# A change to a kernel

A Trainium2 kernel in raw Bass. Each change is traced through the code before it is run; then its result is given, and at the end why.

## The inputs

From the reference program:

~~~python
kernel_name = 'mk_perceiver_d1_seqx_r2_47e76e'
~~~

The reference program's inputs, by name, type and shape:

~~~text
x: float32 [8, 64, 512]
ctx_1024: float32 [8, 1601, 512]
L0_xattn_W_Q: float32 [512, 512]
L0_xattn_b_Q: float32 [512]
L0_xattn_W_K: float32 [512, 512]
L0_xattn_b_K: float32 [512]
L0_xattn_W_V: float32 [512, 512]
L0_xattn_b_V: float32 [512]
L0_xattn_W_O: float32 [512, 512]
L0_xattn_b_O: float32 [512]
L0_attn_Wq: float32 [512, 512]
L0_attn_Wk: float32 [512, 512]
L0_attn_Wv: float32 [512, 512]
L0_attn_lq1: float32 [16]
L0_attn_lq2: float32 [16]
L0_attn_lk1: float32 [16]
L0_attn_lk2: float32 [16]
L0_attn_Wo: float32 [512, 512]
L0_attn_bo: float32 [512]
L0_attn_ln1_g: float32 [512]
L0_attn_ln1_b: float32 [512]
L0_attn_ln2_g: float32 [512]
L0_attn_ln2_b: float32 [512]
L0_attn_W1: float32 [2048, 512]
L0_attn_b1: float32 [2048]
L0_attn_W2: float32 [512, 2048]
L0_attn_b2: float32 [512]
L0_ffn_gate_weight: float32 [32, 512]
L0_ffn_e_score_correction_bias: float32 [32]
L0_ffn_experts_gate_up: float32 [32, 512, 512]
L0_ffn_experts_down: float32 [32, 512, 256]
L0_ffn_shared_gate_w: float32 [512, 512]
L0_ffn_shared_up_w: float32 [512, 512]
L0_ffn_shared_down_w: float32 [512, 512]
~~~

## The kernel

This version passes the check below. Parts that the changes do not touch are left out, as marked.

~~~python
from contextlib import ExitStack
import numpy as np
import concourse.bass as bass
from concourse import mybir
F32 = mybir.dt.float32
F32R = mybir.dt.float32r
ALU = mybir.AluOpType
ACT = mybir.ActivationFunctionType
AX = mybir.AxisListType
P = 128
B, L, D = 8, 64, 512
S = 1601
T = B * L
TT = T // P
KD = D // P
EPS = 1e-5
# ... lines 17 to 43 left out
def queries_and_cross_attention(nc, a, keep):
    ident, ones, wkv_hi, wkv_lo, bk, bv, oT = (keep[n] for n in ("ident", "ones", "wkv_hi", "wkv_lo", "bk", "bv", "oT"))
    wkv_raw, c_hi, c_lo, c_raw, slab, x1, q, k, v, att, att2, small = (
        keep[n] for n in ("wkv_raw", "c_hi", "c_lo", "c_raw", "slab", "x1", "q", "k", "v", "att", "att2", "small"))
    signals = []
    with ExitStack() as ctx:
        def sb(name, shape, dt=F32):
            return ctx.enter_context(nc.sbuf_tensor(name, shape, dt))
        def sem(name):
            signals.append(nc.alloc_semaphore(name))
            return signals[-1]
# ... lines 55 to 61 left out
        size = 4 * KD * D
# ... lines 63 to 81 left out
        ps = ctx.enter_context(nc.psum_tensor("ps_x", [P, 8, 512], F32))
# ... lines 83 to 96 left out
        n_step, n_std_done, inv_step, h_done = sem("t_n_step"), sem("t_n_std_done"), sem("t_inv_step"), sem("t_h_done")
# ... lines 98 to 116 left out
        qx_loaded, qw_loaded, ident_loaded, bq_loaded, bk_loaded, bv_loaded = (
            sem(f"q_{n}_loaded") for n in ("x", "w", "ident", "bq", "bk", "bv"))
        wkv_loaded = [sem(f"q_wkv_loaded{i}") for i in range(2)]
        ones_done, zeros_done, bqs_done = sem("q_ones_done"), sem("q_zeros_done"), sem("q_bqs_done")
        q_step, q_std_done, xn_done, tr_full = sem("q_step"), sem("q_std_done"), sem("q_xn_done"), sem("q_tr_full")
# ... lines 122 to 138 left out
        def _(sp):
# ... lines 140 to 192 left out
            sp.dma_start(ident[:], a["identity"]).then_inc(ident_loaded, 16)
# ... lines 194 to 229 left out
        def _(pool):
            def split(b, c):
# ... lines 232 to 236 left out
                nc.gpsimd.tensor_tensor(c_lo[:, :, chunk(c)], c_raw[:, :, chunk(c)], f32(c_hi[:, :, chunk(c)]),
                                        ALU.subtract).then_inc(split_done, 1)
# ... lines 239 to 252 left out
            def weights(t):
# ... lines 254 to 259 left out
                nc.gpsimd.tensor_tensor(att2[:], w0, w1, ALU.subtract).then_inc(att2_done, 1)
# ... lines 261 to 310 left out
        def _(pe):
# ... lines 312 to 366 left out
            def sums(b, h, g):
                if g == 0:
                    pe.wait_ge(sc_kept, b * 16 + (8 * h + 8))
                else:
# ... lines 371 to 373 left out
                    if tile_in(b) is not None and h == 1:
# ... lines 375 to 379 left out
            def turn(b, h, g, t):
# ... lines 381 to 387 left out
                for st in tiles(t):
                    r = rows(st)
                    for j in range(2):
                        c = 256 * (st % 2) + P * j
                        ins = nc.tensor.transpose(ps[0:r, 6 + n % 2, c:c + P], prob[:, 2 * g + j, P * st:P * st + r], ident[:])
# ... lines 393 to 424 left out
            def turn_h(t):
                pe.wait_ge(h_done, t + 1)
                pe.wait_ge(rsb_done, 4 * (2 * t + 2) + 2)
                for g in range(KD):
                    ins = nc.tensor.transpose(ps[:, AUX, P * g:P * g + P], h_in[:, P * g:P * g + P], ident[:])
# ... lines 430 to 438 left out
            def unit(b, h, last):
# ... lines 440 to 447 left out
                for g in range(2):
                    for t in range(NV):
# ... lines 450 to 460 left out
                        if new is not None and (g, t) == (0, 4):
# ... lines 462 to 465 left out
                        if new is not None and (g, t) == (1, 4):
# ... lines 467 to 470 left out
                        if new is not None and (g, t) == (1, 6) and h == 0:
                            project(new, 0)
                weigh(b, h, 1, NV - 1)
            for n in range(8):
                for half in range(2):
                    keys(0, 0, n, half)
                if n == 1:
                    pe.wait_ge(ident_loaded, 16)
                    for k in range(KD):
                        for t in range(TT):
                            if k == 0:
                                pe.wait_ge(xn_done, t + 1)
                            ins = nc.tensor.transpose(ps[:, 4 + k, P * t:P * t + P], xn[:, t, P * k:P * k + P], ident[:])
                        ins.then_inc(tr_full, 1)
# ... lines 485 to 497 left out
        def _(act):
# ... lines 499 to 513 left out
            def inverses(b, h, g):
                act.wait_ge(inv_done, b * 4 + (2 * h + g + 1))
                for j in range(2):
                    nc.scalar.activation(diag[:, g, j], ident[:], ACT.Copy, scale=rinv[:, 2 * g + j:2 * g + j + 1]
# ... lines 518 to 528 left out
            def std_first(t):
                act.wait_ge(n_step, 5 * t + 5)
                nc.scalar.activation(small["std2"][:, :, t:t + 1], small["var2"][:, :, t:t + 1], ACT.Sqrt).then_inc(n_std_done, 1)
            def root(t):
                act.wait_ge(ms_step, 3 * t + 2)
                nc.scalar.activation(small["rms"][:], small["mse"][:], ACT.Sqrt).then_inc(rms_done, 1)
# ... lines 535 to 555 left out
            def unit(b, h, last):
                nb, nh = (b, 1) if h == 0 else (b + 1, 0)
                new, old = tile_in(b), tile_at(b)
                if h == 0 and old is not None:
                    value(old)
                if h == 1 and new is not None:
                    query_key(new, 0)
                for v in range(NV):
                    values(b, h, v)
                    if v == 2 and h == 1 and old is not None:
# ... lines 566 to 571 left out
                for g in range(2):
                    for t in range(NV):
# ... lines 574 to 583 left out
                        if new is not None and h == 0 and (g, t) == (1, 0):
# ... lines 585 to 587 left out
                        if new is not None and h == 0 and (g, t) == (1, 5):
                            turned_h(new)
                        if new is not None and h == 1 and (g, t) == (0, 5):
# ... lines 591 to 594 left out
            nc.scalar.activation(q_std[:], ones[:, 0:TT], ACT.Sqrt)
# ... lines 596 to 602 left out
            nc.scalar.activation(q_std[:], q_veps[:], ACT.Sqrt).then_inc(q_std_done, 1)
# ... lines 604 to 608 left out
            for m in range(KD):
                act.wait_ge(tr_full, m + 1)
# ... lines 611 to 625 left out
        def _(dve):
            def keys(b, h, n):
                c, m = n // 2, n % 2
                dve.wait_ge(k_hi_done, b * 16 + (8 * h + n + 1))
                nc.vector.scalar_tensor_tensor(kT_lo[:, m, chunk(c)], ps[:, n % KEY_BANKS, 0:CW], bk[:, 2 * h + m:2 * h + m + 1],
                                               f32(kT_hi[:, m, chunk(c)]), ALU.add, ALU.subtract).then_inc(k_lo_done, 1)
            def values(b, h, v):
                w, r = len(tiles(v)), rows(2 * v)
                dve.wait_ge(v_hi_done, b * 14 + (7 * h + v + 1))
                nc.vector.tensor_tensor(vv[0:r, 2 * v:2 * v + w, :, 1].rearrange("p a j c -> p (a j) c"),
                                        ps[0:r, V_BANK[v], 0:256 * w].rearrange("p (a c) -> p a c", c=64),
                                        f32(vv[0:r, 2 * v:2 * v + w, :, 0].rearrange("p a j c -> p (a j) c")),
                                        ALU.subtract).then_inc(v_lo_done, 1)
# ... lines 639 to 651 left out
            def sums(b, h, g):
                dve.wait_ge(exp_done, b * 8 + (4 * h + 2 * g + 2))
                nc.vector.reciprocal(rinv[:, 2 * g:2 * g + 2], psums[:, 2 * g:2 * g + 2]).then_inc(inv_done, 1)
            def turned(b, h, g, t):
# ... lines 656 to 658 left out
                nc.vector.tensor_tensor(pT[0:r, n % 2, 0:w, :, 1].rearrange("p a j c -> p (a j) c"),
                                        ps[0:r, 6 + n % 2, 0:256 * w].rearrange("p (a c) -> p a c", c=P),
                                        f32(pT[0:r, n % 2, 0:w, :, 0].rearrange("p a j c -> p (a j) c")),
                                        ALU.subtract).then_inc(pT_lo_done, 1)
# ... lines 663 to 677 left out
            def tile_sum(t):
# ... lines 679 to 682 left out
                nc.vector.bn_stats(small["stats"][:], x1[:]).then_inc(n_step, 1)
            def tile_variance(t):
                mv, var2, rvar = small["mv"], small["var2"], small["rvar"]
                dve.wait_ge(n_step, 5 * t + 1)
                nc.vector.bn_aggr(mv[:, t], small["stats"][:]).then_inc(n_step, 1)
                dve.wait_ge(n_step, 5 * t + 2)
                nc.vector.tensor_scalar(var2[:, 0, t:t + 1], mv[:, t, 1:2], EPS, None, ALU.add).then_inc(n_step, 1)
                dve.wait_ge(n_step, 5 * t + 3)
                nc.vector.reciprocal(rvar[:], var2[:, 0, t:t + 1]).then_inc(n_step, 1)
                dve.wait_ge(n_step, 5 * t + 4)
                nc.vector.tensor_scalar(var2[:, 1, t:t + 1], mv[:, t, 1:2], rvar[:], EPS, ALU.mult, ALU.add).then_inc(n_step, 1)
            def tile_normed(t):
                mv, rstd2, rboth = small["mv"], small["rstd2"], small["rboth"]
                dve.wait_ge(n_std_done, t + 1)
                nc.vector.reciprocal(rstd2[:, :, t:t + 1], small["std2"][:, :, t:t + 1]).then_inc(inv_step, 1)
# ... lines 698 to 702 left out
                nc.vector.tensor_scalar(h_in, x1[:], mv[:, t, 0:1], rboth[:], ALU.subtract, ALU.mult).then_inc(h_done, 1)
# ... lines 704 to 719 left out
            def less_max(t):
# ... lines 721 to 724 left out
                nc.vector.scalar_tensor_tensor(rows_, rows_, FMAX, small["cmax"][:].unsqueeze(2).to_broadcast([P, 2 * H2, 2 * H2]),
                                               ALU.min, ALU.subtract).then_inc(soft_step, 1)
            def row_sum(t):
# ... lines 728 to 730 left out
                nc.vector.reciprocal(small["rinv"][:], small["rsum"][:]).then_inc(rsum_step, 1)
                dve.wait_ge(rsum_step, 3 * t + 2)
                nc.vector.tensor_scalar(small["rlam"][:], small["rinv"][:, H2:], small["lam"][:], None, ALU.mult).then_inc(rsum_step, 1)
            def mean_square(t):
# ... lines 735 to 738 left out
                nc.vector.tensor_scalar(small["mse"][:], small["ms"][:], c / (2 * D2), c * EPS, ALU.mult, ALU.add).then_inc(ms_step, 1)
            def root(t):
                dve.wait_ge(rms_done, t + 1)
                nc.vector.reciprocal(small["rrms"][:], small["rms"][:]).then_inc(ms_step, 1)
            def behind_values(b, h, v):
# ... lines 744 to 749 left out
                if t is None:
# ... lines 751 to 762 left out
            def behind_turn(b, h, g, s):
                t = tile_in(b)
                if t is not None and h == 0:
# ... lines 766 to 774 left out
                if t is None:
# ... lines 776 to 787 left out
                else:
                    if n in (1, 2, 4, 6, 8, 9):
                        reduce(t, 18 + (1, 2, 4, 6, 8, 9).index(n))
# ... lines 791 to 799 left out
            def lam_value():
                dve.wait_ge(lexp_done, 1)
                nc.vector.tensor_tensor(small["ldif"][:], small["lexp"][:, 0:1], small["lexp"][:, 1:2], ALU.subtract).then_inc(lam_step, 1)
# ... lines 803 to 837 left out
            nc.vector.tensor_tensor(wkv_lo[:, :, 0:D], wkv_raw[:, :, 0:D], f32(wkv_hi[:, :, 0:D]), ALU.subtract).then_inc(wkv_lo_done, 1)
            dve.wait_ge(split_hi, 1)
            nc.vector.tensor_tensor(c_lo[:, :, chunk(0)], c_raw[:, :, chunk(0)], f32(c_hi[:, :, chunk(0)]), ALU.subtract).then_inc(split_done, 1)
            dve.wait_ge(qx_loaded, 16)
            for t in range(TT):
                ins = nc.vector.bn_stats(q_stats[:, t], xn[:, t])
            ins.then_inc(q_step, 1)
            dve.wait_ge(q_step, 1)
            for t in range(TT):
                ins = nc.vector.bn_aggr(q_mv[:, t], q_stats[:, t])
            ins.then_inc(q_step, 1)
            dve.wait_ge(q_step, 2)
            nc.vector.tensor_scalar(q_veps[:], q_mv[:, :, 1], EPS, None, ALU.add).then_inc(q_step, 1)
            dve.wait_ge(q_std_done, 1)
            nc.vector.reciprocal(q_rstd[:], q_std[:]).then_inc(q_step, 1)
            dve.wait_ge(q_step, 4)
            for t in range(TT):
                nc.vector.tensor_scalar(xn[:, t], xn[:, t], q_mv[:, t, 0:1], q_rstd[:, t:t + 1], ALU.subtract,
# ... lines 856 to 862 left out
            nc.vector.scalar_tensor_tensor(wq_lo[:], wq_raw[:], scale, f32(wq_hi[:]), ALU.mult, ALU.subtract).then_inc(wq_lo_done, 1)
            for m in range(KD):
                dve.wait_ge(xT_hi_done, m + 1)
                nc.vector.tensor_tensor(xnT_lo[:, m], ps[:, 4 + m], f32(xnT_hi[:, m]), ALU.subtract).then_inc(xT_lo_done, 1)
# ... lines 867 to 869 left out
            for j in range(2):
                nc.vector.memset(sel[:, j, 64 - 64 * j:128 - 64 * j], 0.0)
                nc.vector.tensor_tensor(sel[:, j, 64 * j:64 * j + 64], ident[:, 0:64], ident[:, 64:128], ALU.add)
# ... lines 873 to 875 left out
            for G in range(KD):
                dve.wait_ge(q_hi_done, G + 1)
                nc.vector.scalar_tensor_tensor(q_lo[:, G], ps[:, 4 + G], bqs[:, G:G + 1], f32(q_hi[:, G]), ALU.add,
                                               ALU.subtract).then_inc(q_lo_done, 1)
            dve.wait_ge(wkv_hi_done, 2)
            nc.vector.tensor_tensor(wkv_lo[:, :, D:], wkv_raw[:, :, D:], f32(wkv_hi[:, :, D:]), ALU.subtract).then_inc(wkv_lo_done, 1)
# ... lines 882 to 886 left out
            add_halves(B - 1, 1, 1)
# ... lines 888 to 919 stand in the diff
    w_loaded, x_loaded, tiles_loaded = keep["w_loaded"], keep["x_loaded"], keep["tiles_loaded"]
# ... lines 921 to 923 left out
    HT = TT - 1
# ... lines 925 to 927 left out
    with ExitStack() as ctx:
        def sb(name, shape, dt=F32):
            return ctx.enter_context(nc.sbuf_tensor(name, shape, dt))
        def sem(name):
            signals.append(nc.alloc_semaphore(name))
            return signals[-1]
# ... lines 934 to 937 left out
        cvar, cstd, crstd = (sb(f"h_{n}", [P, TT]) for n in ("cvar", "cstd", "crstd"))
# ... lines 939 to 945 left out
        ps = ctx.enter_context(nc.psum_tensor("ps_h", [P, 8, 512], F32))
        UP = 5
        OUT_BANK, DOWN_BANK, ON_BANK, CN_BANK = (7, 0, 1, 0), (7, 1, 7, 1), (5, 6, 4, 2), (2, 3, 4, 3)
        stats, mv, var2, std2, rstd2, rvar, rboth = (small[n] for n in ("stats", "mv", "var2", "std2", "rstd2", "rvar", "rboth"))
# ... lines 950 to 953 left out
        o, sq, on = k.rearrange("p a b -> p (a b)"), v.rearrange("p a b -> p (a b)"), q.rearrange("p a b -> p (a b)")
# ... lines 955 to 960 stand in the diff
        prod_done, vprod_done, red_done = sem("h_prod_done"), sem("h_vprod_done"), sem("h_red_done")
# ... lines 962 to 967 left out
        down_full, skip_done, x2_done = sem("h_down_full"), sem("h_skip_done"), sem("h_x2_done")
# ... lines 969 to 971 left out
        def x1_of(t):
            return x1_in[:, t] if t < HT else x1[:]
# ... lines 974 to 994 left out
        def _(sp):
# ... lines 996 to 1001 left out
        def _(pool):
            def product(n):
                if n not in by_pool:
                    return
                m = by_pool.index(n)
# ... lines 1007 to 1015 left out
            def skip(t):
                pool.wait_ge(conn_done, t + 1)
                pool.wait_ge(skip_biased, t + 1)
                nc.gpsimd.tensor_tensor(xt[:, t], x1_of(t), y[:, t], ALU.add).then_inc(skip_done, 1)
# ... lines 1020 to 1023 left out
            for t in range(HT):
                y_bias(t)
            for t in range(HT):
                skip_bias(t)
            for n in range(NQ):
                product(n)
                if n == NQ // 2:
                    y_bias(HT)
                    skip_bias(HT)
            for t in range(HT):
# ... lines 1034 to 1040 left out
            nc.gpsimd.tensor_tensor(att2[:], w01[:, 0], w01[:, 1], ALU.subtract).then_inc(att2_done, 1)
# ... lines 1042 to 1048 left out
            skip(HT)
        @block.scalar
        def _(act):
# ... lines 1052 to 1060 left out
            def std_second(t):
                act.wait_ge(c_step, 3 * t + 3)
                nc.scalar.activation(cstd[:, t:t + 1], cvar[:, t:t + 1], ACT.Sqrt).then_inc(c_std_done, 1)
# ... lines 1064 to 1078 left out
            for t in range(HT):
                turned_o(t)
            act.wait_ge(n_step, 5)
            nc.scalar.activation(std2[:, :, HT:], var2[:, :, HT:], ACT.Sqrt).then_inc(n_std_done, 1)
# ... lines 1083 to 1090 left out
            nc.scalar.copy(v.rearrange("p d h -> p h d"), ps[:, 4].rearrange("p (h d) -> p h d", h=H2)).then_inc(qkv_done, 1)
            act.wait_ge(c_loaded, 32)
# ... lines 1093 to 1099 stand in the diff
                    turned_c(1)
                if n == 12:
# ... lines 1102 to 1105 left out
                if n == 28:
                    act.wait_ge(ms_step, 2)
                    nc.scalar.activation(rms[:], mse[:], ACT.Sqrt).then_inc(rms_done, 1)
# ... lines 1109 to 1116 left out
        def _(dve):
            def reduce(n):
                what, i = kind(n)
                out, width = (att, 4 * H2) if what == "qk" else (o, 4 * D2)
                if n in by_pool:
                    m = by_pool.index(n)
                    summed = prod[:, m % NP]
                    dve.wait_ge(prod_done, m + 1)
                else:
                    m = by_vector.index(n)
# ... lines 1127 to 1134 left out
            def normed_once(t):
                if t == HT:
                    dve.wait_ge(r_step, 2)
                nc.vector.tensor_scalar(y[:, t], x1_of(t), mv[:, t, 0:1], rstd2[:, 0, t:t + 1], ALU.subtract, ALU.mult).then_inc(y_done, 1)
            def connect(t):
# ... lines 1140 to 1143 left out
                nc.vector.bn_stats(cstats[:, t], y[:, t]).then_inc(c_step, 1)
                dve.wait_ge(c_step, 3 * t + 1)
                nc.vector.bn_aggr(cmv[:, t], cstats[:, t]).then_inc(c_step, 1)
                dve.wait_ge(c_step, 3 * t + 2)
                nc.vector.tensor_scalar(cvar[:, t:t + 1], cmv[:, t, 1:2], EPS, None, ALU.add).then_inc(c_step, 1)
            def connection_normed(t):
                dve.wait_ge(c_std_done, t + 1)
                nc.vector.reciprocal(crstd[:, t:t + 1], cstd[:, t:t + 1]).then_inc(cr_done, 1)
# ... lines 1152 to 1154 left out
                nc.vector.tensor_scalar(cn[:, t % 2], y[:, t], cmv[:, t, 0:1], crstd[:, t:t + 1], ALU.subtract, ALU.mult).then_inc(cn_done, 1)
            def second_skip(t):
# ... lines 1157 to 1162 stand in the diff
            dve.wait_ge(x1_biased, 1)
            dve.wait_ge(x1_full, 1)
            nc.vector.tensor_tensor(x1[:], ps[:, 0], x1[:], ALU.add).then_inc(x1_done, 1)
            dve.wait_ge(x1_done, 1)
            nc.vector.bn_stats(stats[:], x1[:]).then_inc(n_step, 1)
            dve.wait_ge(n_step, 1)
            nc.vector.bn_aggr(mv[:, HT], stats[:]).then_inc(n_step, 1)
            dve.wait_ge(n_step, 2)
            nc.vector.tensor_scalar(var2[:, 0, HT:], mv[:, HT, 1:2], EPS, None, ALU.add).then_inc(n_step, 1)
            dve.wait_ge(n_step, 3)
            nc.vector.reciprocal(rvar[:], var2[:, 0, HT:]).then_inc(n_step, 1)
            dve.wait_ge(n_step, 4)
            nc.vector.tensor_scalar(var2[:, 1, HT:], mv[:, HT, 1:2], rvar[:], EPS, ALU.mult, ALU.add).then_inc(n_step, 1)
            dve.wait_ge(n_std_done, 1)
            nc.vector.reciprocal(rstd2[:, :, HT:], std2[:, :, HT:]).then_inc(r_step, 1)
            dve.wait_ge(r_step, 1)
            nc.vector.tensor_tensor(rboth[:], rstd2[:, 0, HT:], rstd2[:, 1, HT:], ALU.mult).then_inc(r_step, 1)
            dve.wait_ge(r_step, 2)
            nc.vector.tensor_scalar(h, x1[:], mv[:, HT, 0:1], rboth[:], ALU.subtract, ALU.mult).then_inc(h_done, 1)
            connect(0)
            normed_once(HT)
# ... lines 1184 to 1203 left out
            nc.vector.scalar_tensor_tensor(rows_, rows_, FMAX, cmax[:].unsqueeze(2).to_broadcast([P, 2 * H2, 2 * H2]), ALU.min,
                                           ALU.subtract).then_inc(soft_step, 1)
# ... lines 1206 to 1209 left out
            nc.vector.reciprocal(rinv[:], rsum[:]).then_inc(rsum_step, 1)
# ... lines 1211 to 1218 left out
            nc.vector.tensor_scalar(mse[:], ms[:], c / (2 * D2), c * EPS, ALU.mult, ALU.add).then_inc(ms_step, 1)
            second_skip(0)
            dve.wait_ge(rms_done, 1)
            nc.vector.reciprocal(rrms[:], rms[:]).then_inc(ms_step, 1)
# ... lines 1223 to 1230 stand in the diff
                if t < 2:
                    pe.wait_ge(tiles_loaded, 32)
# ... lines 1233 to 1235 left out
                src = on_in[:, t] if t < 2 else on
                for g in range(KD):
                    ins = nc.tensor.transpose(ps[:, ON_BANK[t], P * g:P * g + P], src[:, P * g:P * g + P], ident[:])
# ... lines 1239 to 1257 left out
            def turn_c(t):
# ... lines 1259 to 1262 left out
                for g in range(KD):
                    ins = nc.tensor.transpose(ps[:, CN_BANK[t], P * g:P * g + P], cn[:, t % 2, P * g:P * g + P], ident[:])
# ... lines 1265 to 1280 left out
            def down(n):
                t, f = n // FT, n % FT
                bank = ps[:, DOWN_BANK[t]]
                if f == 0:
                    if t < 2:
                        pe.wait_ge(conn_done, 2 * t + 1)
                    else:
                        pe.wait_ge(x2_done, t - 1)
# ... lines 1289 to 1303 left out
            for g in range(KD):
                ins = nc.tensor.transpose(ps[:, 1, P * g:P * g + P], h[:, P * g:P * g + P], ident[:])
# ... lines 1306 to 1330 left out
def route_and_experts(nc, a, keep):
    ident, ones, x2 = keep["ident"], keep["ones"], keep["x"]
    AHEAD = U
    WG, WE = KD * 2 * I, KD * 2 * I + (I // P) * D
    assert NBLK <= P
    with ExitStack() as ctx:
        def sb(name, shape, dt=F32):
# ... lines 1338 to 1343 stand in the diff
        gu_hi_2 = nc.sbuf_base - 4 * KD * 2 * I
        assert 4 * T * 4 <= 4 * KD * 2 * I
# ... lines 1346 to 1352 left out
        row_in = sb("e_row_in", [P, U], mybir.dt.uint32)
# ... lines 1354 to 1360 stand in the diff
        hid, hT = (mix2[:, U * I * n:U * I * (n + 1)].rearrange("p (u d) -> p u d", u=U) for n in range(2))
# ... lines 1362 to 1364 left out
        mT = mix2[:, 0:KD * T].rearrange("p (k n) -> p k n", k=KD)
        assert 2 * WE == U * (D + 2 * I) == 3 * TT * D and KD * T <= 2 * U * I
        zero = sb("e_zero", [P, TT + 1, D])
        dump, undump, dump_row = sb("e_dump", [P, 1]), sb("e_undump", [P, 1]), sb("e_dump_row", [P, 1], mybir.dt.uint32)
# ... lines 1369 to 1375 stand in the diff
        ggt, geq, gcum, gsel = (sb(f"r_{n}", [P, TT, NG]) for n in ("ggt", "geq", "gcum", "gsel"))
        gleft = sb("r_gleft", [P, TT])
        masked, etop = sb("r_masked", [P, TT, E]), sb("r_etop", [P, TT, 8])
        egt, eeq, ecum, esel = (sb(f"r_{n}", [P, TT, E]) for n in ("egt", "eeq", "ecum", "esel"))
# ... lines 1380 to 1386 left out
        s_sg, s_t1 = (nc.alloc_sbuf_tensor_at(f"r_{n}", [P, 2, T], F32, offset=gu_hi_2 + 8 * T * i) for i, n in enumerate(("sg", "t1")))
        s_hid = sb("r_hid", [P, 2, 2, T])
        ps = ctx.enter_context(nc.psum_tensor("ps_e", [P, 8, 512], F32))
        INFO, XT, GU, HT, DN = range(5)
# ... lines 1391 to 1407 left out
        xm_done, tr_full, m_done = sem("r_xm_done"), sem("r_tr_full"), [sem(f"r_m_done{i}") for i in range(2)]
        logit_full, score_done = sem("r_logit_full"), sem("r_score_done")
        step, sel_done, rank_full = sem("r_step"), sem("r_sel_done"), sem("r_rank_full")
# ... lines 1411 to 1417 stand in the diff
        def dn(s):
# ... lines 1419 to 1435 left out
        def _(sp):
# ... lines 1437 to 1448 left out
            sp.dma_start(bias[:], a["e_bias"].partition_broadcast(P)).then_inc(b_loaded, 16)
# ... lines 1450 to 1456 stand in the diff
            sp.dma_start(a["acc1"].rearrange("(t p) d -> p t d", p=P), zero[:]).then_inc(acc_begun, 16)
# ... lines 1458 to 1462 left out
            sp.wait_ge(x2_done, TT)
            sp.dma_start(a["acc0"][0:T].rearrange("(t p) d -> p t d", p=P), x2[:]).then_inc(acc_begun, 16)
# ... lines 1465 to 1484 left out
        def _(pool):
# ... lines 1486 to 1497 left out
            def split_low(i, r):
                wait_turn(pool, gu_hi_done, nth(i, r, plus=1))
                nc.gpsimd.tensor_tensor(gu_lo[:, r % U, 3], gu_raw[:, r % U, 3], f32(gu_hi[:, r % 3, 3]), ALU.subtract).then_inc(gu_lo3_done, 1)
            nc.gpsimd.memset(zero[:], 0.0).then_inc(zero_done, 1)
            pool.wait_ge(xm_stored, 16)
            for r in range(AHEAD):
                gather(0, r)
                if r >= AHEAD - 2:
                    split_low(0, r + 2 - AHEAD)
# ... lines 1507 to 1513 left out
            with pool.Fori(0, turns(pool)) as i:
                for r in range(U):
                    gather(i, r + AHEAD)
                    split_low(i, r + 2)
                    scatter(i, r)
        @block.vector
# ... lines 1520 to 1526 stand in the diff
            dve.wait_ge(b_loaded, 64)
# ... lines 1528 to 1531 left out
            def pick_slots(i, r):
# ... lines 1533 to 1537 left out
                nc.vector.tensor_tensor(rel[:, b], place[:, bass.ds(e, 1)].squeeze(1),
                                        slot[:, bass.ds(j + (P + NBLK), 1)].to_broadcast([P, TT]), ALU.subtract).then_inc(rel_done, 1)
# ... lines 1540 to 1543 left out
            def split_low(i, r):
                dve.wait_ge(gu_hi_done, nth(i, r, plus=1))
                nc.vector.tensor_tensor(gu_lo[:, r % U, 0:3], gu_raw[:, r % U, 0:3], f32(gu_hi[:, r % 3, 0:3]), ALU.subtract).then_inc(gu_lo_done, 1)
            def turned_low(i, r):
                dve.wait_ge(xT_hi_done, nth(i, r, plus=1))
                nc.vector.tensor_tensor(xT_lo[:, r % 2], ps[:, XT], f32(xT_hi[:, r % 2]), ALU.subtract).then_inc(xT_lo_done, 1)
# ... lines 1550 to 1572 left out
            def link(ins):
                steps[0] += 1
                ins.then_inc(step, 1)
                dve.wait_ge(step, steps[0])
            def first(n, values, top, gt, eq, cum, left, sel, width):
                for t in range(TT):
                    ins = nc.vector.max(top[:, t], values[:, t])
                link(ins)
                level = top[:, :, n - 1:n].to_broadcast([P, TT, width])
# ... lines 1582 to 1588 left out
                link(nc.vector.tensor_tensor(eq[:], eq[:], cum[:], ALU.mult))
                link(nc.vector.tensor_tensor(sel[:], gt[:], eq[:], ALU.add))
# ... lines 1591 to 1599 stand in the diff
            first(TOPKG, gmax, gtop, ggt, geq, gcum, gleft, gsel, NG)
            link(nc.vector.tensor_tensor(masked[:].rearrange("p t (g s) -> p (t g) s", g=NG), sfc[:].rearrange("p t (g s) -> p (t g) s", g=NG),
# ... lines 1602 to 1607 left out
            link(nc.vector.reciprocal(winv[:], wsum[:]))
# ... lines 1609 to 1618 left out
            nc.vector.tensor_tensor(told[:, :, :, 4], weight[:], f32(told[:, :, :, 3]), ALU.subtract)
# ... lines 1620 to 1626 left out
            link(nc.vector.tensor_tensor(base[:], cblk[:], nblk[:], ALU.subtract))
# ... lines 1628 to 1633 left out
            nc.vector.tensor_scalar(spread[:], ident[:], owns[:], float(E - 1), ALU.mult, ALU.min).then_inc(spread_done, 1)
# ... lines 1635 to 1641 left out
            shared_hidden(0)
            shared_hidden(1)
            for r in range(AHEAD):
                if r + 1 < AHEAD:
                    pick_slots(0, r + 1)
# ... lines 1647 to 1654 stand in the diff
                nc.vector.tensor_tensor(x2[:, t], ps[:, 4 + t], x2[:, t], ALU.add).then_inc(x2_done, 1)
                if t in (1, 2):
                    turned_low(0, t - 1)
            pick_slots(0, AHEAD)
            hidden(0, 0)
            with dve.Fori(0, turns(dve)) as i:
                for r in range(U):
                    rows_in(i, r + AHEAD)
                    split_low(i, r + 2)
                    turned_low(i, r + 2)
                    pick_slots(i, r + AHEAD + 1)
# ... lines 1666 to 1670 left out
        def _(act):
            def turned(i, r):
# ... lines 1673 to 1675 left out
                nc.scalar.copy(xT_hi[:, r % 2], ps[:, XT]).then_inc(xT_hi_done, 1)
# ... lines 1677 to 1681 left out
            def gates(i, r):
                act.wait_ge(gu_full, nth(i, r, plus=1))
                nc.scalar.activation(sg[:, r % U], ps[:, GU, 0:I], ACT.Sigmoid).then_inc(sg_done, 1)
# ... lines 1685 to 1691 stand in the diff
            act.wait_ge(logit_full, 1)
            nc.scalar.activation(score[:].rearrange("p t e -> p (t e)"), ps[:, 0, 0:TT * E], ACT.Sigmoid).then_inc(score_done, 1)
            for n in range(4):
# ... lines 1695 to 1701 stand in the diff
                split_high(0, r)
            turned(0, 0)
# ... lines 1704 to 1716 left out
        def _(pe):
            def look_up(i, r):
                b = r % U
                pe.wait_ge(pick_done, nth(i, r, plus=1))
                if not isinstance(i, int) or r:
                    pe.wait_ge(info_done, nth(i, r))
                for t in range(TT):
                    ins = nc.tensor.matmul(ps[:, INFO, 0:NF], pick[:, r % 2, t], facts[:, b, t], start=(t == 0), stop=(t == TT - 1))
                ins.then_inc(info_full, 1)
            def turn(i, r):
# ... lines 1727 to 1730 left out
                for g in range(KD):
                    ins = nc.tensor.transpose(ps[:, XT, P * g:P * g + P], xg[:, b, P * g:P * g + P], ident[:])
                ins.then_inc(xT_full, 1)
            def gate_up(i, r):
# ... lines 1735 to 1738 left out
                for g in range(KD):
                    c = slice(P * g, P * g + P)
                    ins = mm3(nc, ps[:, GU], xT_hi[:, r % 2, c], xT_lo[:, r % 2, c], gu_hi[:, r % 3, g], gu_lo[:, b, g],
                              g == 0, g == KD - 1)
                ins.then_inc(gu_full, 1)
            def turn_hidden(i, r):
                b = r % U
                pe.wait_ge(hid_done, nth(i, r, plus=1))
                for m in range(I // P):
                    ins = nc.tensor.transpose(ps[:, HT, P * m:P * m + P], hid[:, b, P * m:P * m + P], ident[:])
# ... lines 1749 to 1755 left out
                ins.then_inc(dn_full, 1)
            def shared_up(n, u):
# ... lines 1758 to 1768 stand in the diff
                pe.wait_ge(s_hid_done, 4)
                for n in range(4):
                    s, m = n // 2, n % 2
# ... lines 1772 to 1782 stand in the diff
            for t in range(TT):
                for g in range(KD):
                    ins = nc.tensor.matmul(ps[:, 0, E * t:E * t + E], mT[:, g, P * t:P * t + P], gate[:, g], start=(g == 0), stop=(g == KD - 1))
# ... lines 1786 to 1791 stand in the diff
                nc.tensor.matmul(ps[:, 1, 0:E], ones[:], esel[:, t], start=(t == 0), stop=(t == TT - 1))
            for t in range(TT):
                c = slice(E * (t + 1), E * (t + 2))
                for u in range(t):
# ... lines 1796 to 1809 stand in the diff
            n = turns(pe)
            shared_down(1)
# ... lines 1812 to 1816 left out
            pe.wait_ge(x2_done, TT)
            with pe.Fori(0, n) as i:
                for r in range(U):
                    look_up(i, r + AHEAD)
# ... lines 1821 to 1830 left out
def build(nc, a):
# ... lines 1832 to 1837 left out
    with ExitStack() as ctx:
        def sb(stack, name, shape, dt=F32):
            return stack.enter_context(nc.sbuf_tensor(name, shape, dt))
        keep = {"ident": sb(ctx, "ident", [P, P]), "ones": sb(ctx, "ones", [P, P]), "bk": sb(ctx, "bk", [P, KD]),
                "bv": sb(ctx, "bv", [P, KD]), "x": sb(ctx, "x_tok", [P, TT, D])}
        with ExitStack() as own:
# ... lines 1844 to 1846 left out
            keep["wkv_raw"] = nc.alloc_sbuf_tensor_at("wkv_raw", [P, KD, 2 * D], F32, offset=nc.sbuf_base - 8 * KD * D)
            keep["c_hi"] = sb(own, "c_hi", [P, KD, SP_], F32R)
            keep["c_lo"] = sb(own, "c_lo", [P, KD, SP_], F32R)
            top = nc.sbuf_base
            keep["c_raw"] = nc.alloc_sbuf_tensor_at("c_raw", [P, KD, SP_], F32, offset=nc.sbuf_base - 4 * KD * SP_)
# ... lines 1852 to 1857 left out
            shapes = {"stats": [6], "mv": [TT, 2], "var2": [2, TT], "std2": [2, TT], "rstd2": [2, TT], "rvar": [1], "rboth": [1],
                      "rmax": [2 * H2], "cmax": [2 * H2], "rsum": [2 * H2], "rinv": [2 * H2], "rlam": [H2],
                      "ms": [H2], "mse": [H2], "rms": [H2], "rrms": [H2], "cols1": [2, KD],
                      "lam4": [4, D2], "lprod": [2, D2], "lsum": [2], "lexp": [2], "ldif": [1], "lam": [1]}
# ... lines 1862 to 1867 stand in the diff
            keep["rows"] = [spare[8][:, 3 * D:], spare[9][:, 2 * D:3 * D], spare[9][:, 3 * D:]]
            keep["row_loaded"] = nc.alloc_semaphore("h_row_loaded")
            keep["w_loaded"] = [nc.alloc_semaphore(f"h_w_loaded{i}") for i in range(NSLAB)]
            keep["x_loaded"], keep["tiles_loaded"] = nc.alloc_semaphore("h_x_loaded"), nc.alloc_semaphore("h_tiles_loaded")
# ... lines 1872 to 1878 left out
def _layout(i):
# ... lines 1880 to 1885 left out
    gu, dn = f("experts_gate_up").transpose(0, 2, 1), f("experts_down").transpose(0, 2, 1)
# ... lines 1887 to 1893 left out
    return {
# ... lines 1895 to 1911 left out
        "w_gu": np.stack([_by_rows(w) for w in gu]),
# ... lines 1913 to 1924 left out
~~~

## The check

Each version is built for the chip and then run in the instruction-level simulator with its race detector on. The run must end, and the outputs must be finite and agree with the reference within bounds. A version can fail by a data race, a semaphore race, a deadlock, NaN or inf, wrong values, a read of memory that it has not written, or a refusal by the build. The simulator fills memory that was never written with NaN and refuses most reads of bytes that still belong to an earlier tile.

## Change 1, to the kernel above

~~~diff
--- before.py
+++ after.py
@@ -888,32 +888,6 @@
             output(B - 1, 1, 1)
     nc.clear_and_free_semaphores(signals)
     nc.all_engine_barrier()
-def normaliser(nc, sb, sem, name):
-    stats, mv = sb(name + "_stats", [P, TT, 6]), sb(name + "_mv", [P, TT, 2])
-    veps, std, rstd = (sb(f"{name}_{n}", [P, TT]) for n in ("veps", "std", "rstd"))
-    step, std_done = sem(name + "_step"), sem(name + "_std_done")
-    def on_vector(dve, src, dst, done, ready=None):
-        for t in range(TT):
-            if ready is not None:
-                dve.wait_ge(ready, t + 1)
-            ins = nc.vector.bn_stats(stats[:, t], src[:, t])
-        ins.then_inc(step, 1)
-        dve.wait_ge(step, 1)
-        for t in range(TT):
-            ins = nc.vector.bn_aggr(mv[:, t], stats[:, t])
-        ins.then_inc(step, 1)
-        dve.wait_ge(step, 2)
-        nc.vector.tensor_scalar(veps[:], mv[:, :, 1], EPS, None, ALU.add).then_inc(step, 1)
-        dve.wait_ge(std_done, 1)
-        nc.vector.reciprocal(rstd[:], std[:]).then_inc(step, 1)
-        dve.wait_ge(step, 4)
-        for t in range(TT):
-            nc.vector.tensor_scalar(dst[:, t], src[:, t], mv[:, t, 0:1], rstd[:, t:t + 1], ALU.subtract,
-                                    ALU.mult).then_inc(done, 1)
-    def on_scalar(act):
-        act.wait_ge(step, 3)
-        nc.scalar.activation(std[:], veps[:], ACT.Sqrt).then_inc(std_done, 1)
-    return on_vector, on_scalar
 def last_head_and_feed_forward(nc, a, keep):
     ident, ones, bv, oT, xt, small = (keep[n] for n in ("ident", "ones", "bv", "oT", "x", "small"))
     x1, q, k, v, att, att2, slab, x1_in, on_in = (keep[n] for n in ("x1", "q", "k", "v", "att", "att2", "slab", "x1_in", "on_in"))
@@ -955,6 +929,10 @@
         z1 = vprod[:, 0]
         c_loaded = sem("h_c_loaded")
         x1_biased, y_biased, skip_biased = sem("h_x1_biased"), sem("h_y_biased"), sem("h_skip_biased")
+        xm = nc.alloc_sbuf_tensor_at("h_xm", [P, TT, D], F32, offset=keep["xm_at"])
+        xstats, xmv = sb("h_xstats", [P, HT, 6]), sb("h_xmv", [P, HT, 2])
+        xvar, xstd, xrstd = (sb(f"h_{n}", [P, HT]) for n in ("xvar", "xstd", "xrstd"))
+        x_step, x_std_done, xm_done = sem("h_x_step"), sem("h_x_std_done"), sem("h_xm_done")
         o_biased, x1_full, x1_done = sem("h_o_biased"), sem("h_x1_full"), sem("h_x1_done")
         n_step, n_std_done, r_step, y_done, h_done = (sem(f"h_{n}") for n in ("n_step", "n_std_done", "r_step", "y_done", "h_done"))
         hT_full, hT_done, qkv_full, qkv_done = sem("h_hT_full"), sem("h_hT_done"), sem("h_qkv_full"), sem("h_qkv_done")
@@ -1093,7 +1071,12 @@
             std_second(0)
             turned_c(0)
             std_second(1)
+            def std_third(t):
+                act.wait_ge(x_step, 4 * t + 3)
+                nc.scalar.activation(xstd[:, t:t + 1], xvar[:, t:t + 1], ACT.Sqrt).then_inc(x_std_done, 1)
             for n in range(4 * FT):
+                if n in (48, 52, 60):
+                    std_third((48, 52, 60).index(n))
                 if n == 4:
                     std_second(2)
                 if n == 8:
@@ -1157,6 +1140,18 @@
                 dve.wait_ge(skip_done, t + 1)
                 dve.wait_ge(down_full, FT * t + FT)
                 nc.vector.tensor_tensor(xt[:, t], ps[:, DOWN_BANK[t]], xt[:, t], ALU.add).then_inc(x2_done, 1)
+            def measured(t):
+                dve.wait_ge(x2_done, t + 1)
+                nc.vector.bn_stats(xstats[:, t], xt[:, t]).then_inc(x_step, 1)
+                dve.wait_ge(x_step, 4 * t + 1)
+                nc.vector.bn_aggr(xmv[:, t], xstats[:, t]).then_inc(x_step, 1)
+                dve.wait_ge(x_step, 4 * t + 2)
+                nc.vector.tensor_scalar(xvar[:, t:t + 1], xmv[:, t, 1:2], EPS, None, ALU.add).then_inc(x_step, 1)
+            def normed_third(t):
+                dve.wait_ge(x_std_done, t + 1)
+                nc.vector.reciprocal(xrstd[:, t:t + 1], xstd[:, t:t + 1]).then_inc(x_step, 1)
+                dve.wait_ge(x_step, 4 * t + 4)
+                nc.vector.tensor_scalar(xm[:, t], xt[:, t], xmv[:, t, 0:1], xrstd[:, t:t + 1], ALU.subtract, ALU.mult).then_inc(xm_done, 1)
             dve.wait_ge(tiles_loaded, 32)
             for t in range(HT):
                 normed_once(t)
@@ -1223,8 +1218,14 @@
             connect(3)
             connection_normed(3)
             second_skip(1)
+            for t in range(2):
+                measured(t)
+                normed_third(t)
             second_skip(2)
+            measured(2)
+            normed_third(2)
             second_skip(3)
+            dve.wait_ge(xm_done, HT)
         @block.tensor
         def _(pe):
             def turn_o(t):
@@ -1338,6 +1339,9 @@
             return ctx.enter_context(nc.sbuf_tensor(name, shape, dt))
         def sem(name):
             return ctx.enter_context(nc.semaphore(name))
+        xT_hi = sb("e_xT_hi", [P, 2, D], F32R)
+        assert nc.sbuf_base == keep["xm_at"]
+        xm = sb("r_xm", [P, TT, D])
         gu_raw = sb("e_gu_raw", [P, U, KD, 2 * I])
         gu_lo = nc.alloc_sbuf_tensor_at("e_gu_lo", [P, U, KD, 2 * I], F32R, offset=nc.sbuf_base - 4 * U * KD * 2 * I)
         gu_hi = sb("e_gu_hi", [P, 3, KD, 2 * I], F32R)
@@ -1354,7 +1358,7 @@
         far = sb("e_far", [P, U])
         row_out = sb("e_row_out", [P, U], mybir.dt.uint32)
         xg = sb("e_xg", [P, U, D])
-        xT_hi, xT_lo = (sb(f"e_xT_{n}", [P, 2, D], F32R) for n in ("hi", "lo"))
+        xT_lo = sb("e_xT_lo", [P, 2, D], F32R)
         mix, mix2 = sb("e_mix", [P, U * (D + 2 * I)]), sb("e_mix2", [P, 2 * U * I])
         y = mix[:, 0:U * D].rearrange("p (u d) -> p u d", u=U)
         sg, t1 = (mix[:, U * D + U * I * n:U * D + U * I * (n + 1)].rearrange("p (u d) -> p u d", u=U) for n in range(2))
@@ -1369,7 +1373,7 @@
         slot, token = sb("slot_sb", [P, P + 2 * NBLK]), sb("token_sb", [P, TT])
         place, fact = sb("place", [P, E, TT]), sb("fact", [P, E, TT * NF], F32R)
         owner_, nturn_ = sb("owner", [P, NBLK], mybir.dt.int32), sb("nturn", [P, 1], mybir.dt.int32)
-        xm = sb("r_xm", [P, TT, D])
+        HT = TT - 1
         gate, bias, before = sb("r_gate", [P, KD, E]), sb("r_bias", [P, E]), sb("r_before", [P, P])
         score, sfc = sb("r_score", [P, TT, E]), sb("r_sfc", [P, TT, E])
         gmax, gtop = sb("r_gmax", [P, TT, NG]), sb("r_gtop", [P, TT, 8])
@@ -1411,7 +1415,10 @@
         spread_done, owner_full, tables_done = sem("r_spread_done"), sem("r_owner_full"), sem("r_tables_done")
         up_full, s_sg_done, s_t1_done, s_hid_done, down_full, x2_done = (
             sem(f"r_{n}") for n in ("up_full", "sg_done", "t1_done", "hid_done", "down_full", "x2_done"))
-        norm, norm_act = normaliser(nc, sb, sem, "r_n")
+        stats, mv = sb("r_stats", [P, 6]), sb("r_mv", [P, 2])
+        veps, std, rstd = (sb(f"r_{n}", [P, 1]) for n in ("veps", "std", "rstd"))
+        n_step, n_std_done = sem("r_n_step"), sem("r_n_std_done")
+        UP_BANK = (4, 6, 2, 4)
         block = ctx.enter_context(nc.Block())
         def gu(s):
             return raw[:, s, 0:WG].rearrange("p (k n) -> p k n", k=KD)
@@ -1450,7 +1457,7 @@
             sp.dma_start(before[:], a["before"]).then_inc(b_loaded, 16)
             sp.dma_start(slot[:], a["slot"].partition_broadcast(P)).then_inc(b_loaded, 16)
             sp.dma_start(token[:], a["token"]).then_inc(b_loaded, 16)
-            sp.wait_ge(xm_done, TT)
+            sp.wait_ge(xm_done, 1)
             sp.dma_start(a["xm_dram"].rearrange("(t p) d -> p t d", p=P), xm[:]).then_inc(xm_stored, 16)
             sp.dma_start(raw[:, 1], a["shared"][1]).then_inc(w_loaded[1], 16)
             sp.wait_ge(zero_done, 1)
@@ -1520,7 +1527,15 @@
         def _(dve):
             nc.vector.memset(one[:], 1.0).then_inc(started, 1)
             nc.vector.memset(onesE[:], 1.0)
-            norm(dve, x2, xm, xm_done)
+            nc.vector.bn_stats(stats[:], x2[:, HT]).then_inc(n_step, 1)
+            dve.wait_ge(n_step, 1)
+            nc.vector.bn_aggr(mv[:], stats[:]).then_inc(n_step, 1)
+            dve.wait_ge(n_step, 2)
+            nc.vector.tensor_scalar(veps[:], mv[:, 1:2], EPS, None, ALU.add).then_inc(n_step, 1)
+            dve.wait_ge(n_std_done, 1)
+            nc.vector.reciprocal(rstd[:], std[:]).then_inc(n_step, 1)
+            dve.wait_ge(n_step, 4)
+            nc.vector.tensor_scalar(xm[:, HT], x2[:, HT], mv[:, 0:1], rstd[:], ALU.subtract, ALU.mult).then_inc(xm_done, 1)
             for g in (1, 3):
                 dve.wait_ge(tr_full, g + 1)
                 nc.vector.tensor_copy(mT[:, g], ps[:, g]).then_inc(m_done[1], 1)
@@ -1591,9 +1606,9 @@
             def shared_hidden(n):
                 s, m = n // 2, n % 2
                 dve.wait_ge(s_sg_done, n + 1)
-                nc.vector.tensor_tensor(s_t1[:, m], ps[:, 4 + 2 * m], s_sg[:, m], ALU.mult).then_inc(s_t1_done, 1)
+                nc.vector.tensor_tensor(s_t1[:, m], ps[:, UP_BANK[n]], s_sg[:, m], ALU.mult).then_inc(s_t1_done, 1)
                 dve.wait_ge(s_t1_done, n + 1)
-                nc.vector.tensor_tensor(s_hid[:, s, m], ps[:, 5 + 2 * m], s_t1[:, m], ALU.mult).then_inc(s_hid_done, 1)
+                nc.vector.tensor_tensor(s_hid[:, s, m], ps[:, UP_BANK[n] + 1], s_t1[:, m], ALU.mult).then_inc(s_hid_done, 1)
             dve.wait_ge(score_done, 1)
             link(nc.vector.tensor_tensor(sfc[:], score[:], bias[:].unsqueeze(1).to_broadcast([P, TT, E]), ALU.add))
             link(nc.vector.tensor_reduce(gmax[:], sfc[:].rearrange("p t (g s) -> p t g s", g=NG), AX.X, ALU.max))
@@ -1647,8 +1662,8 @@
                 else:
                     split_low(0, 0)
                 rows_in(0, r)
-                if r in (2, 4):
-                    shared_hidden(1 + r // 2)
+                if r in (2, 3):
+                    shared_hidden(r)
             split_low(0, 1)
             for t in range(TT):
                 dve.wait_ge(down_full, t + 1)
@@ -1685,7 +1700,8 @@
             def hidden_turned(i, r):
                 act.wait_ge(hT_full, nth(i, r, plus=1))
                 nc.scalar.copy(hT[:, r % U], ps[:, HT, 0:I]).then_inc(hT_done, 1)
-            norm_act(act)
+            act.wait_ge(n_step, 3)
+            nc.scalar.activation(std[:], veps[:], ACT.Sqrt).then_inc(n_std_done, 1)
             for g in (0, 2):
                 act.wait_ge(tr_full, g + 1)
                 nc.scalar.copy(mT[:, g], ps[:, g]).then_inc(m_done[0], 1)
@@ -1695,7 +1711,7 @@
                 act.wait_ge(up_full, n + 1)
                 if n >= 2:
                     act.wait_ge(s_t1_done, n - 1)
-                nc.scalar.activation(s_sg[:, n % 2], ps[:, 4 + 2 * (n % 2)], ACT.Sigmoid).then_inc(s_sg_done, 1)
+                nc.scalar.activation(s_sg[:, n % 2], ps[:, UP_BANK[n]], ACT.Sigmoid).then_inc(s_sg_done, 1)
             for r in range(3):
                 if r == 2:
                     act.wait_ge(s_hid_done, 4)
@@ -1758,11 +1774,11 @@
                 s, m = n // 2, n % 2
                 if u == 0:
                     pe.wait_ge(w_loaded[s], 16)
-                    if s:
-                        pe.wait_ge(s_hid_done, m + 1)
+                    if n == 3:
+                        pe.wait_ge(s_hid_done, 1)
                 c = slice(I * u + P * m, I * u + P * m + P)
                 for g in range(KD):
-                    ins = nc.tensor.matmul(ps[:, 4 + 2 * m + u], gu(s)[:, g, c], mT[:, g], start=(g == 0), stop=(g == KD - 1))
+                    ins = nc.tensor.matmul(ps[:, UP_BANK[n] + u], gu(s)[:, g, c], mT[:, g], start=(g == 0), stop=(g == KD - 1))
                 if u == 1:
                     ins.then_inc(up_full, 1)
             def shared_down(t):
@@ -1772,11 +1788,11 @@
                     ins = nc.tensor.matmul(ps[:, 4 + t], s_hid[:, s, m, P * t:P * t + P], dn(s)[:, m], start=(n == 0), stop=(n == 3))
                 ins.then_inc(down_full, 1)
             for g in range(KD):
-                for t in range(TT):
-                    if g == 0:
-                        pe.wait_ge(xm_done, t + 1)
-                    ins = nc.tensor.transpose(ps[:, g, P * t:P * t + P], xm[:, t, P * g:P * g + P], ident[:])
-                ins.then_inc(tr_full, 1)
+                for t in range(HT):
+                    nc.tensor.transpose(ps[:, g, P * t:P * t + P], xm[:, t, P * g:P * g + P], ident[:])
+            pe.wait_ge(xm_done, 1)
+            for g in range(KD):
+                nc.tensor.transpose(ps[:, g, P * HT:], xm[:, HT, P * g:P * g + P], ident[:]).then_inc(tr_full, 1)
             pe.wait_ge(g_loaded, 16)
             for i in range(2):
                 pe.wait_ge(m_done[i], 2)
@@ -1786,6 +1802,7 @@
             ins.then_inc(logit_full, 1)
             shared_up(0, 0)
             shared_up(0, 1)
+            shared_up(1, 0)
             pe.wait_ge(b_loaded, 64)
             pe.wait_ge(sel_done, 1)
             for t in range(TT):
@@ -1796,14 +1813,18 @@
                     nc.tensor.matmul(ps[:, 1, c], ones[:], esel[:, u], start=(u == 0), stop=False)
                 ins = nc.tensor.matmul(ps[:, 1, c], before[:], esel[:, t], start=(t == 0), stop=True)
             ins.then_inc(rank_full, 1)
-            shared_up(1, 0)
+            shared_up(1, 1)
             pe.wait_ge(spread_done, 1)
             nc.tensor.matmul(ps[:, 0, 0:P], ones[:], spread[:], start=True, stop=True).then_inc(owner_full, 1)
-            shared_up(1, 1)
+            shared_up(2, 0)
             look_up(0, 0)
-            for r in range(1, AHEAD - 1):
-                shared_up(2 + (r - 1) // 2, (r - 1) % 2)
-                look_up(0, r)
+            shared_up(2, 1)
+            look_up(0, 1)
+            shared_up(3, 0)
+            look_up(0, 2)
+            shared_up(3, 1)
+            look_up(0, 3)
+            look_up(0, 4)
             shared_down(0)
             look_up(0, AHEAD - 1)
             pe.wait_ge(tables_done, 2)
@@ -1862,6 +1883,7 @@
             keep["small"] = {n: sb(own, "t_" + n, [P] + s) for n, s in shapes.items()}
             size = 2 * KD * SP_ + 4 * KD * D
             spare = nc.alloc_sbuf_tensor_at("spare", [P, size], F32, offset=top - 4 * size)
+            keep["xm_at"] = top - 4 * size
             spare = [spare[:, KD * D * i:KD * D * (i + 1)] for i in range(10)]
             keep["slabs"] = {s: spare[s - 1].rearrange("p (k n) -> p k n", k=KD) for s in range(1, 9)}
             keep["x1_in"], keep["on_in"] = (spare[i][:, 0:n * D].rearrange("p (t d) -> p t d", d=D) for i, n in ((8, TT - 1), (9, TT - 2)))
~~~

### Trace

1. Hunks in order.
 - `normaliser` is deleted.
 - Feed-forward phase: adds `h_xm` at `keep["xm_at"]`, small statistics tiles, and semaphores `x_step`, `x_std_done`, `xm_done`.
 - ACT there: adds `std_third` at n = 48, 52, 60.
 - DVE there: adds `measured` and `normed_third` for tiles 0..2, and a final `xm_done` wait.
 - Expert phase: `e_xT_hi` and `r_xm` are moved to the front, with an assert on `nc.sbuf_base`.
 - `HT = TT - 1` and one-tile statistics are added there. The SP wait on `xm_done` drops from TT to 1.
 - `UP_BANK = (4, 6, 2, 4)` replaces banks 4 + 2m. `shared_hidden` moves to r = 2, 3.
 - PE transposes tiles 0..2 without a wait. `shared_up` and `look_up` are reordered.
 - `keep["xm_at"] = top - 4 * size`.

2. Deleted function. The only printed caller, `norm, norm_act = normaliser(nc, sb, sem, "r_n")`, goes with it, and so do both uses, `norm(dve, ...)` and `norm_act(act)`. The query phase has its own inline `q_step` code.

3. `x_step` counts. For t=0, bn_stats gives 1, bn_aggr 2, tensor_scalar 3 and reciprocal 4. ACT waits `4 * t + 3` = 3 and DVE waits 4 before the last step. For t=1 the values are 5, 6, 7, 8 with ACT at 7. For t=2 they are 9 to 12 with ACT at 11. All increments come from DVE in one chain, and each reader of a fresh statistic has a wait, which the Trainium skill (VectorE page) requires even on the same engine. The final tensor_scalar reads `xmv`, which is covered by the 4t+2 wait.

4. Can ACT and DVE block each other? ACT at n=48 needs `measured(0)`, which sits behind `connect(3)`, `connection_normed(3)` and `second_skip(1)`. The last needs `down_full` = 2·FT. The constants 48, 52 and 60 inside `4 * FT` fit FT=16, so that is 32 downs, all of units n ≤ 31, which ACT has passed. At n=52, `measured(1)` needs only `std_third(0)`. At n=60, `second_skip(2)` needs 48 downs (n ≤ 47), and ACT has finished 0..59, leaving 12 units of slack for PE's lag. PE's own waits, `x2_done` 1 for t=2 and 2 for t=3, come from skips ahead of the new code. No cycle appears.

5. Where does `h_xm` lie? It is [P, 4, 512] floats = 8192 bytes at the start of `spare`, exactly `spare[0]`, which is `keep["slabs"][1]` (KD·D = 2048 floats). Can slab 1 still hold a live weight when `normed_third(0)` writes? Tiles 2 and 3 still use the up and down weights then. With hidden width FT·P = 2048 those are eight slabs. The slab assignment is in left-out lines. The printed order puts `connect(3)` before the first write of `xm`; connect runs per tile through t=3, so any slab holding only the connection weight is dead by then. Delaying `measured(0)` past `connect(3)` agrees with that. Nothing printed contradicts it, and nothing printed proves it.

6. Only `xm[:, 0..2]` are written there; tile 3 is written later. `xt[:, t]` is complete by `dve.wait_ge(x2_done, t + 1)`, with the Pool skip waited for inside `second_skip`.

7. Handover. DVE ends with `wait_ge(xm_done, HT)` = 3, so all three writes have landed before the phase ends. `r_xm` must have the same address: `assert nc.sbuf_base == keep["xm_at"]` is evaluated after 2·512·4 = 4096 bytes of `e_xT_hi`. The lines that allocate what precedes `wkv_hi` (1844 to 1846) are left out, so the 4096-byte gap cannot be added up. If it holds, the bytes coincide and no other expert tile covers them, since `gu_raw` begins after `xm`. `e_xT_hi` lies below it. The tiles are moved, not enlarged, and `gu_hi_2` is computed from `nc.sbuf_base` afterwards.

8. Name `HT` in the expert phase. `HT = TT - 1` is followed by `INFO, XT, GU, HT, DN = range(5)`, which rebinds HT. Does the closure see the wrong value? range gives HT = 3, and TT = 512/128 = 4 gives TT-1 = 3. Both are 3, so `x2[:, HT]`, `range(HT)` and `ps[:, HT, 0:I]` all stay right. The collision is harmless.

9. Tile 3 statistics. `n_step` runs 1, 2, 3, ACT waits 3, reciprocal makes 4, DVE waits 4, and `xm_done` becomes 1. Shapes: `stats` [P,6], `mv` [P,2], scalars [P,1]. SP waits 1, then stores all of `xm`; tiles 0..2 come from before the phase boundary.

10. PE transposes. Tiles 0..2 go to columns 0..383 of banks 0..3 at once, then after `xm_done` tile 3 goes to `P * HT:` = 384..511 and increments `tr_full`. The Trainium skill (TensorE page) states that matmuls complete in program order, so `tr_full` = g+1 covers the bank's earlier transposes. Each quarter is a lone transpose, so cleared written-bits lose nothing.

11. PSUM banks: n=0 uses 4,5; n=1 uses 6,7; n=2 uses 2,3; n=3 uses 4,5. Banks 2 and 3 earlier held `mT` sources read by ACT (g=2) and DVE (g=3); PE waits `m_done[i]` 2 for both before the logits. Selection uses banks 0 and 1 only. For n=3, `s_hid_done` 1 means `s_hid(0)` read bank 5, after the `s_t1` read of bank 4, itself after the sigmoid read of bank 4. `shared_down` writes 4..7 after `s_hid_done` 4. `gate_up` uses GU = 2 only after that, so n=2 has been read.

12. Removed wait: n=2 no longer waits for `s_hid_done`. Is `s_t1[:, 0]` overwritten too early? DVE does `shared_hidden(2)` after `rows_in(0, 2)`, which needs look-up 2; PE issues that after `shared_up(3, 0)` and its wait for `s_hid_done` 1. For `s_t1[:, 1]`, n=3 is no longer ordered by count 2, but the reader `s_hid(1)` and the writer are both DVE, whose queue is strict FIFO, with pick and row steps and their waits between them. `s_sg` reuse stays guarded by ACT's `s_t1_done, n - 1`.

13. Deadlock in the new order? The old loop gives AHEAD = 6. PE runs up(2,0), look 0, up(2,1), look 1, up(3,0), look 2, up(3,1), look 3, look 4, down(0), look 5. Look 3 needs pick 4, issued by DVE at the start of r=2. At r=2, `shared_hidden(2)` needs `up_full` 3, already ahead of look 1. At r=3, `shared_hidden(3)` needs `up_full` 4, ahead of look 3. Look 4 needs pick 5, issued at the start of r=3. Down(0) then finds `s_hid_done` 4. ACT's order n = 0..3 matches PE's. `w_loaded[1]` follows the `xm` store and does not depend on later PE work.

14. Weighing. Semaphores, PSUM banks, order and the shadowed `HT` all close. The riskiest access is `nc.vector.tensor_scalar(xm[:, t], ...)` into slab 1, whose last use is in left-out lines; the placement after `connect(3)` supports it. The assert on the base is the second open point. No printed line shows a fault, so the forecast is a pass, with a data race over slab 1 the likeliest alternative.

Verdict before the run: it passes the check (chance of passing: 78 in 100).

### Result

The version read memory that it had not written, or went out of bounds.

~~~text
RuntimeError: Attempt to read data for sbuf tensor r_xm (id: 101) accessed memory that's potentially conflicting with
  - h_xm_11964 (line 932, 
~~~

## Trying a fix

The message, cut after "(line 932,", says that a read through `r_xm` (id 101) met bytes still belonging to `h_xm`. In feed-forward, `normed_third` writes tiles 0..2 through `h_xm`, allocated at `keep["xm_at"]`. The expert phase asserts the same address and makes a second tensor, `sb("r_xm", [P, TT, D])`, but writes only `xm[:, HT]`, HT = 3. PE's opening transposes read tiles 0..2 through `r_xm`, and so does the SP store. Equal addresses do not hand over ownership. The change's split of writer and reader over two tensors set this off. A repair can give both phases one tensor, while `r_xm` still reserves the space. `build` is the place, since `keep["xm_at"]` set there visibly reaches both phases. The other printed cross-phase tensors read here, `x2` and `ident`, already share handles.

~~~diff
--- before.py
+++ after.py
@@ -930,5 +930,5 @@
         c_loaded = sem("h_c_loaded")
         x1_biased, y_biased, skip_biased = sem("h_x1_biased"), sem("h_y_biased"), sem("h_skip_biased")
-        xm = nc.alloc_sbuf_tensor_at("h_xm", [P, TT, D], F32, offset=keep["xm_at"])
+        xm = keep["xm"]
         xstats, xmv = sb("h_xstats", [P, HT, 6]), sb("h_xmv", [P, HT, 2])
         xvar, xstd, xrstd = (sb(f"h_{n}", [P, HT]) for n in ("xvar", "xstd", "xrstd"))
@@ -1342,5 +1342,6 @@
         xT_hi = sb("e_xT_hi", [P, 2, D], F32R)
         assert nc.sbuf_base == keep["xm_at"]
-        xm = sb("r_xm", [P, TT, D])
+        sb("r_xm", [P, TT, D])
+        xm = keep["xm"]
         gu_raw = sb("e_gu_raw", [P, U, KD, 2 * I])
         gu_lo = nc.alloc_sbuf_tensor_at("e_gu_lo", [P, U, KD, 2 * I], F32R, offset=nc.sbuf_base - 4 * U * KD * 2 * I)
@@ -1885,4 +1886,5 @@
             spare = nc.alloc_sbuf_tensor_at("spare", [P, size], F32, offset=top - 4 * size)
             keep["xm_at"] = top - 4 * size
+            keep["xm"] = nc.alloc_sbuf_tensor_at("h_xm", [P, TT, D], F32, offset=keep["xm_at"])
             spare = [spare[:, KD * D * i:KD * D * (i + 1)] for i in range(10)]
             keep["slabs"] = {s: spare[s - 1].rearrange("p (k n) -> p k n", k=KD) for s in range(1, 9)}
~~~

Tiles 0..2 and tile 3 are then written and read through one tensor, so the transposes and the store find their own bytes. `r_xm` stays as an unaccessed reservation of 8192 bytes, which keeps every later address and the assert unchanged. The remaining risk is a fault that the first one hid: a race over slab 1, or one in the reordered shared expert. The run reached the expert phase without a refused slab read, which favours a pass. Chance of passing: 82 in 100.

The patched version passed the check.

The run confirms that one handle removes the refusal, and no second fault appeared; it was not run on a chip. The patch only quiets the check: addresses, writes, reads and order are as before. It gives up no part of the change. The list "`x2` and `ident`" in the try leaves out `ones`, which crosses the phases through `keep` too.

## Why change 1 failed

The rule that decides the case comes from the check's text: most reads are refused when their bytes still belong to an earlier tile. The runs show that an equal address does not pass them on, while one shared tensor does.

Before the change, `norm(dve, x2, xm, xm_done)` wrote all four tiles inside the expert phase, through the same `r_xm` that PE and SP then read. The message does not show the reading instruction.

On a chip the addresses coincide by the assert, and DVE's `dve.wait_ge(xm_done, HT)` holds until the three writes have landed. The failing version would likely read the intended values there; not run. The repair mends the ownership of the bytes and no wrong data.

The trace in hindsight. Step 7 went wrong. It said `r_xm` "must have the same address" and that, if the gap holds, "the bytes coincide", then treated the handover as a matter of address and timing. It assumed that data written under one tensor name may be read under another. Asking who wrote tiles 0 to 2 as `r_xm` gives nobody.

Step 9 repeated the slip by letting SP store all of `xm` because the other tiles "come from before the phase boundary". Step 10 followed the early transposes for bank order only and never asked under which name their source had been written.

Step 14's "No printed line shows a fault" was false: the separate allocation of `r_xm` is printed, and so is the lone write of `xm[:, HT]` under it. It put the main risk on a race over slab 1. The patched version keeps that placement and passed, so the simulator did not object to it. Step 8's finding on `HT` holds: both bindings give 3.

To carry over. When a change carries data from one phase to the next by allocating a second tensor at the same address, check for each part read that it was written through the same tensor; for most reads, equal addresses and a completed wait do not satisfy this simulator.
